# A change to a kernel

A Trainium2 kernel in raw Bass. Each change is traced through the code before it is run; then its result is given, and at the end why.

## The inputs

From the reference program:

~~~python
kernel_name = 'mk_conv_preact_d2_conv_nhwc768_r2_94e408'
~~~

The reference program's inputs, by name, type and shape:

~~~text
x: float32 [4, 32, 32, 384]
L0_conv_in_proj_w: float32 [384, 384]
L0_conv_conv_w: float32 [192, 1, 3, 3]
L0_conv_conv_b: float32 [192]
L0_conv_x_proj_w: float32 [4, 56, 192]
L0_conv_dt_projs_w: float32 [4, 192, 24]
L0_conv_dt_projs_b: float32 [4, 192]
L0_conv_A_logs: float32 [768, 16]
L0_conv_Ds: float32 [768]
L0_conv_out_norm_g: float32 [192]
L0_conv_out_norm_b: float32 [192]
L0_conv_out_proj_w: float32 [384, 192]
L1_conv_w_qkv: float32 [384, 1152]
L1_conv_b_qkv: float32 [1152]
L1_conv_w_proj: float32 [384, 384]
L1_conv_b_proj: float32 [384]
L1_conv_rel_pos_h: float32 [95, 32]
L1_conv_rel_pos_w: float32 [95, 32]
~~~

## The kernel

This version passes the check below. Parts that the changes do not touch are left out, as marked.

~~~python
from contextlib import ExitStack
import concourse.bass as bass
from concourse import mybir
P = 128
B, IMG, C = 4, 32, 384
L = IMG * IMG
CT = C // P
HALF = L // 2
DI, NST, RANK, DIRS = 192, 16, 24, 4
SEQ = DIRS * DI // P
XT = 64
ITEMS = SEQ * NST
NH, HD = 12, 32
HG = P // HD
GROUPS = NH // HG
QB = L // P
STEPS = QB * HG
REL = 2 * IMG - 1
ATT_SCALE = float(HD) ** -0.5
GN_EPS = 1e-5
LN_EPS = 1e-5
SMALL = 2.0 ** -7
DT_AT, EXP_AT, LN_AT, SERIES_AT, SERIES_END_AT, THIRD_AT, PICK_AT, DELTA_AT, DU_AT = 6, 7, 9, 7, 8, 11, 9, 11, 13
C_LAG, ACC_LAG = 3, 5
R3 = 3
A_LOG_MAX = 80.0
TILE_ORDER = [0, 3, 1, 4, 2, 5]
# ... lines 28 to 30 left out
ALU = mybir.AluOpType
ACT = mybir.ActivationFunctionType
AX_X = mybir.AxisListType.X
KEPT = {
# ... lines 35 to 37 left out
SCAN_MATS = {"w_in": (3 * P, C), "w_xdbl": (3 * P, 2 * P), "w_dt": (P, SEQ * P)}
ATT_MATS = {"w_qkv": (3 * P, 3 * C), "cos": (P, L), "sin": (P, L)}
TAIL_MATS = {"w_out": (2 * P, C), "w_proj": (3 * P, C)}
COLS = {
# ... lines 42 to 45 left out
    def __init__(self, sem, per_image, unit=1):
        self.sem, self.per_image, self.unit = sem, per_image, unit
    def after(self, b, n):
        return n * self.unit
def build(nc, x, mats, cols, sel_in, onehot, b_rows, out):
    ctx = ExitStack()
    with ctx:
        def sb(name, shape, dt=F32):
            return ctx.enter_context(nc.sbuf_tensor(name, shape, dt))
        def signal(name, per_image, unit=1):
            return Signal(ctx.enter_context(nc.semaphore(name)), per_image, unit)
        X = sb("residual", [P, CT, L])
        XN = sb("normed", [P, CT, L])
        W = {}
        for name, (rows, width) in (KEPT | TAIL_MATS).items():
            W[name] = sb(name, [min(rows, P), max(rows // P, 1), width])
        COL = {name: sb(name, [P, width]) for name, width in COLS.items()}
        one = sb("one", [P, 1])
        eps = sb("eps", [P, 1])
        a_neg = sb("a_neg", [P, SEQ * NST])
        a_low = sb("a_low", [P, SEQ * NST])
        a_inf = sb("a_inf", [P, SEQ * NST])
        skip_sum = sb("skip_sum", [P, 2])
# ... lines 69 to 78 left out
        arena = sb("arena", [P, M0 * HALF + 34 * L])
        PS = ctx.enter_context(nc.psum_tensor("PS", [P, 8 * HALF], F32))
        def banks(k, n=2):
            return PS[:, k * HALF:(k + n) * HALF]
        PADDED = PS[:, 2 * HALF:2 * HALF + (IMG // 2 + 2) * IMG]
        def place_mats(which, at):
            for name, (rows, width) in which.items():
                k = max(rows // P, 1)
                W[name] = arena[:, at:at + k * width].rearrange("p (k c) -> p k c", k=k)
                at += k * width
            return at
        at = place_mats(SCAN_MATS, 0)
        SEL = arena[0:3 * 2 * NST, at:at + 3 * NST * P // 2].bitcast(BF16).rearrange("p (s c) -> p s c", c=P)
        place_mats(ATT_MATS, 0)
        def from_mats(k, n=1):
            o = M0 * HALF + k * L
            return arena[:, o:o + n * L].rearrange("p (n l) -> p n l", n=n)
        U, YSB, ZS, DTS = from_mats(0, 3), from_mats(3, 3), from_mats(6, 2), from_mats(8)[:, 0, :]
        BCS = from_mats(9, 2).rearrange("p n l -> p (n l)").bitcast(BF16).rearrange("p (g l) -> p g l", g=4)
        DELTA, DU = from_mats(11, 2), from_mats(13, 2)
        SE, SQ3, SR = [from_mats(15 + k)[:, 0, :] for k in range(3)]
        MASK = from_mats(18)[:, 0, 0:L // 4].bitcast(U8)
        R_HC = 4
        HS, DA, BSB, DBU, HC = (from_mats(19, 2), from_mats(21, 3), from_mats(24, R3), from_mats(27, R3),
                                from_mats(30, R_HC))
        CONV = from_mats(19, 2)
        BROWS = from_mats(20)[:, 0, :]
        BCP = from_mats(21, 2).rearrange("p n l -> p (n l)").bitcast(BF16)[:, 0:3 * L].rearrange(
            "p (a l) -> p a l", a=3)
        REST = from_mats(23, 2)
        YF, SQ, RSTD = from_mats(11, 2), from_mats(13, 2), from_mats(15)[:, 0, :]
        QX, KX = from_mats(19, HG), from_mats(23, HG)
        V = from_mats(0, 3).rearrange("p n l -> p (n l)").rearrange("p (t c) -> p t c", t=QB)
        OT = from_mats(3, 3)
        PR = from_mats(6, 2)
        QKC = from_mats(8, 3)
        RELC = from_mats(30, 4).rearrange("p (g a) l -> p g a l", g=2)
        PT = from_mats(11, 8).rearrange("p n l -> p (n l)").rearrange("p (s j t q) -> p s j t q", s=2, j=HG, t=QB)
        RAW = [from_mats(k)[:, 0, h * HALF:(h + 1) * HALF] for k in (27, 17) for h in range(2)]
        RT1, RT2 = [from_mats(28 + k)[:, 0, :].rearrange("p (s l) -> p s l", s=2) for k in range(2)]
        OUT = from_mats(27, 3)
        RT = from_mats(10)[:, 0, :]
# ... lines 121 to 123 left out
        a_exp = ctx.enter_context(nc.semaphore("a_exp"))
        image_done = ctx.enter_context(nc.semaphore("image_done"))
        clearing = ctx.enter_context(nc.semaphore("clearing"))
        image_open = ctx.enter_context(nc.semaphore("image_open"))
# ... lines 128 to 132 left out
        out_stored = ctx.enter_context(nc.semaphore("out_stored"))
        conv_input_done = ctx.enter_context(nc.semaphore("conv_input_done"))
# ... lines 135 to 151 left out
        bc_hi = signal("bc_hi", 1)
        bc_mid = signal("bc_mid", 1)
        bc_split = signal("bc_split", 1)
        bcs_loaded = signal("bcs_loaded", 12, 16)
# ... lines 156 to 158 left out
        dt_full = signal("dt_full", SEQ)
        dt_free = signal("dt_free", SEQ)
        cslot_full = signal("cslot_full", ITEMS)
        soft_e = signal("soft_e", SEQ)
        soft_ln = signal("soft_ln", SEQ)
        soft_q = signal("soft_q", SEQ)
        soft_q2 = signal("soft_q2", SEQ)
# ... lines 166 to 171 left out
        scan_done = signal("scan_done", ITEMS)
        hc_ready = signal("hc_ready", ITEMS)
        acc_done = signal("acc_done", ITEMS)
        y_saved = signal("y_saved", 3)
# ... lines 176 to 211 left out
        dve_step = signal("dve_step", 0)
        act_step = signal("act_step", 0)
        def steps(eng, sig, b):
            count = [0]
            def link(ins):
                count[0] += 1
                ins.then_inc(sig.sem, 1)
                eng.wait_ge(sig.sem, sig.after(b, count[0]))
            return link
        per_image = range(x_loaded.sem.num, act_step.sem.num + 1)
        def leave_image(eng, b):
            eng.sem_inc(image_done, 1)
            eng.wait_ge(image_open, b + 1)
        PREPARED = [(0, "q"), (0, "k"), (1, "q"), (2, "q"), (1, "k"), (2, "k")]
        PLACE = {(0, "q"): 0, (0, "k"): 1, (1, "q"): 0, (2, "q"): 2, (1, "k"): 1, (2, "k"): 1}
        JOBS = [[(kind, n) for kind in ("proj", "turn", "rel") for n in range(4)],
# ... lines 228 to 231 left out
        START = [(m, ()) for m in range(5)] + [(5, (0,)), (6, ()), (7, (1,)), (8, (2,)), (9, (3,)), (10, (4,)),
                                               (11, (5,)), (None, (6, 7))]
        JOB_AT = [{2 + m * 7 // 5: m for m in range(len(JOBS[1]))}, {6 + 4 * m: m for m in range(len(JOBS[2]))}, {}]
        ROPE_FOR, REL_FOR = [4, 10, 12], [4, 12, 12]
        def job_bank(phase, m):
            return 7 if phase else 4 + m % 4
        def last_use(n):
            return n - 4 if n < 6 else n - 2
        LATE = [("sums", 0), ("norm", 0, 0), ("norm", 1, 0), ("sums", 1), ("norm", 0, 1), ("norm", 1, 1),
                ("next",), None, None, ("sums", 2), ("norm", 2, 0), ("proj", 0, 0), ("proj", 1, 0), ("proj", 2, 0)]
        LATE_AT = {2 * m + 2: job for m, job in enumerate(LATE) if job}
        def norm_count(g, h):
            return 2 * h + g + 1 if g < 2 else 5 + h
        N_COLUMNS = len(COLS) + 1
        LATER = [name for name in KEPT if name != "group_mean"]
        N_CONST = len(LATER) + len(TAIL_MATS)
# ... lines 248 to 250 left out
            def load_mats(which, sig):
                for name in which:
                    rows = which[name][0]
                    at = W[name][:, :, :] if name in KEPT or name in TAIL_MATS else W[name]
                    sp.dma_start(at, mats[name].rearrange("(k p) c -> p k c", k=max(rows // P, 1))
                                 ).then_inc(sig.sem, 16)
            def load_scan(i, sig):
                sp.dma_start(XN[:, :, :], x[bass.ds(i, 1), :, :].rearrange("o (k p) l -> p (o k) l", p=P)
                             ).then_inc(sig.sem, 16)
                load_mats(SCAN_MATS, sig)
                sp.dma_start(SEL, sel_in).then_inc(sig.sem, 16)
# ... lines 262 to 296 left out
                def operands(g, j):
                    rows = slice(HD * j, HD * j + HD)
                    return [(QX[0:HD, j, :], QKC[rows, PLACE[g, "q"], :]),
                            (KX[0:HD, j, :], QKC[rows, PLACE[g, "k"], :]),
                            (QX[HD:2 * HD, j, :], RELC[j::HG, g // 2, 0, :]),
                            (QX[2 * HD:3 * HD, j, :], RELC[j::HG, g // 2, 1, :])]
# ... lines 303 to 326 left out
        def _(pe):
            pe.wait_ge(columns.sem, 16 * N_COLUMNS)
            def half_product(dst, h, pairs):
                for k, (lhs, rhs) in enumerate(pairs):
                    last = pe.matmul(dst, lhs, rhs(h), start=(k == 0), stop=(k == len(pairs) - 1))
                return last
            def product(dst, pairs):
                for h in range(2):
                    for k, (lhs, rhs) in enumerate(pairs):
                        last = pe.matmul(dst[:, h * HALF:(h + 1) * HALF], lhs, rhs(h),
                                         start=(k == 0), stop=(k == len(pairs) - 1))
                return last
            def flat(ap):
                return lambda h: ap[:, h * HALF:(h + 1) * HALF]
            def turned(ap):
                return lambda h: ap.rearrange("p (w h) -> p h w", h=IMG)[:, h * (IMG // 2):(h + 1) * (IMG // 2), :]
            def group_stats(ready, done, n, bank):
                pe.wait_ge(ready.sem, n)
                for m in range(CT):
                    near = [k for k in range(CT) if abs(k - m) <= 1]
                    for k in near:
                        last = pe.matmul(PS[:, bank * HALF + 2 * m:bank * HALF + 2 * m + 2],
                                         W["group_mean"][:, k, m * P:(m + 1) * P], mv[:, k, :],
                                         start=(k == near[0]), stop=(k == near[-1]), skip_group_check=True)
                last.then_inc(done.sem, 1)
            group_stats(first_gn[0], first_gn[1], 1, 7)
            pe.wait_ge(xn_first.sem, 1)
            pe.wait_ge(first_mats.sem, first_mats.after(0, len(SCAN_MATS) + 1))
            xn = [flat(XN[:, k, :]) for k in range(CT)]
            def conv_input():
                product(banks(4), [(W["w_in"][:, k, 0:P], xn[k]) for k in range(CT)]).then_inc(conv_input_done, 1)
            conv_input()
            with pe.Fori(0, B) as b:
# ... lines 360 to 370 left out
                def x_proj(which, k):
                    for h in range(2):
                        last = pe.matmul(banks(4 + 2 * which + h, 1), W["w_xdbl"][:, k, which * P:(which + 1) * P],
                                         U[:, k, h * HALF:(h + 1) * HALF], start=(k == 0), stop=(k == 2),
                                         skip_group_check=True)
                    return last
                def dt_product(s):
                    if s:
                        pe.wait_ge(dt_free.sem, dt_free.after(b, s))
                    t = TILE_ORDER[s]
                    product(banks(0), [(W["w_dt"][:, 0, t * P:(t + 1) * P], flat(DTS))]
                            ).then_inc(dt_full.sem, 1)
                def broadcast(dst, i, c):
                    s, n = divmod(i, NST)
                    t = TILE_ORDER[s]
                    return product(dst, [(SEL[:, (t % 3) * NST + n, :], flat(BCS[0:96, 2 * (t // 3) + c, :]))])
                def c_product(i):
                    if i >= 2:
                        pe.wait_ge(hc_ready.sem, hc_ready.after(b, i - 1))
                    broadcast(banks(2 + 2 * (i % 2)), i, 1).then_inc(cslot_full.sem, 1)
                def accumulate(i):
                    pe.wait_ge(hc_ready.sem, hc_ready.after(b, i + 1))
                    pair, k = divmod(i, 2 * NST)
                    if k == 0 and pair:
                        pe.wait_ge(y_saved.sem, y_saved.after(b, pair))
                    for h in range(2):
                        last = pe.matmul(banks(6)[:, h * HALF:(h + 1) * HALF], W["ident"][:, 0, :],
                                         HC[:, i % R_HC, h * HALF:(h + 1) * HALF],
                                         start=(k == 0), stop=(k == 2 * NST - 1), skip_group_check=True)
                    last.then_inc(acc_done.sem, 1)
                pe.wait_ge(z_read.sem, z_read.after(b, 1))
                pe.wait_ge(u_ready.sem, u_ready.after(b, 1))
# ... lines 403 to 411 left out
                pe.wait_ge(consts.sem, 16 * N_CONST)
                pe.wait_ge(bcs_loaded.sem, bcs_loaded.after(b, 12))
                for i in range(ITEMS):
                    s, n = divmod(i, NST)
                    if n == DT_AT - 2 and s < SEQ - 1:
                        dt_product(s + 1)
                    if i >= C_LAG:
                        c_product(i - C_LAG)
                    if i >= ACC_LAG:
                        accumulate(i - ACC_LAG)
                def bank(k, h):
                    return banks(2 * k + h, 1)
                low, high, idn = W["to_low"][:, 0, :], W["to_high"][:, 0, :], W["ident"][:, 0, :]
                def add_sums(dst, h, lhs, rhs, start=False, stop=False):
                    return pe.matmul(dst, lhs, rhs(h), start=start, stop=stop, skip_group_check=True)
                for i in range(ITEMS, ITEMS + ACC_LAG):
                    if i - C_LAG < ITEMS:
                        c_product(i - C_LAG)
                    accumulate(i - ACC_LAG)
                    if i == ITEMS:
                        pe.wait_ge(dt_free.sem, dt_free.after(b, SEQ))
                        for h in range(2):
                            add_sums(bank(0, h), h, idn, flat(YSB[:, 0, :]), start=True)
                    elif i == ITEMS + 1:
                        for h in range(2):
                            add_sums(bank(0, h), h, low, turned(YSB[:, 1, :]))
                    elif i == ITEMS + 2:
                        pe.wait_ge(hc_ready.sem, hc_ready.after(b, ITEMS - 1))
                        for h in range(2):
                            add_sums(bank(1, h)[0:XT, :], h, idn[:, 0:XT], flat(YSB[:, 1, :]), start=True)
                pe.wait_ge(y_saved.sem, y_saved.after(b, 3))
                for h in range(2):
                    add_sums(bank(0, h), h, high, turned(YSB[:, 2, :]), stop=True)
# ... lines 445 to 465 left out
                def value_product(t, k):
                    if t >= 4 and k == 0:
                        pe.wait_ge(v_saved.sem, v_saved.after(b, t - 3))
                    last = pe.matmul(banks(t % 4, 1)[:, 0:C], XN[:, k, t * P:(t + 1) * P],
                                     W["w_qkv"][:, k, 2 * C:3 * C], start=(k == 0), stop=(k == CT - 1))
                    if k == CT - 1:
                        last.then_inc(v_psum.sem, 1)
# ... lines 473 to 510 left out
                def scores(s):
                    g, k = divmod(s, STEPS)
                    qb, j = divmod(k, HG)
                    if qb == 0:
                        pe.wait_ge(head_loaded[j].sem, head_loaded[j].after(b, 4 * (g + 1)))
                    if s >= 2:
                        pe.wait_ge(exp_done.sem, exp_done.after(b, s - 1))
                    product(banks(2 * (s % 2)), [(QX[0:3 * HD, j, qb * P:(qb + 1) * P], flat(KX[0:3 * HD, j, :]))]
                            ).then_inc(s_psum.sem, 1)
                def turn_probs(s):
                    pe.wait_ge(exp_done.sem, exp_done.after(b, s + 1))
                    if s:
                        pe.wait_ge(pt_saved.sem, pt_saved.after(b, s))
                    for t in range(QB):
                        last = pe.transpose(banks(4)[:, t * P:(t + 1) * P], PR[:, s % 2, t * P:(t + 1) * P], idn)
                    last.then_inc(pt_psum.sem, 1)
                def weigh(n):
                    g = n // QB
                    pe.wait_ge(pt_saved.sem, pt_saved.after(b, HG * (n + 1)))
                    if n:
                        pe.wait_ge(o_saved.sem, o_saved.after(b, n))
                    for t in range(QB):
                        for j in range(HG):
                            head = HG * g + j
                            last = pe.matmul(banks(6, 1)[HD * j:HD * j + HD, (n % 2) * P:(n % 2 + 1) * P],
                                             V[:, t, head * HD:(head + 1) * HD], PT[:, n % 2, j, t, :],
                                             start=(t == 0), stop=(t == QB - 1), skip_group_check=True)
                    last.then_inc(o_psum.sem, 1)
# ... lines 539 to 574 left out
                def project(m, ks):
                    for k in ks:
                        last = pe.matmul(banks(m, 1), W["w_proj"][:, k, m * P:(m + 1) * P], OT[:, k, HALF:L],
                                         start=(k == 0), stop=(k == CT - 1), skip_group_check=True)
                    return last
# ... lines 580 to 614 left out
        def _(dve):
            dve.memset(one[:, :], 1.0)
            dve.memset(eps[:, :], LN_EPS)
            dve.wait_ge(columns.sem, 16 * N_COLUMNS)
            dve.tensor_scalar(a_inf[:, :], COL["a_log"][:, :], A_LOG_MAX, -200.0, ALU.is_gt, ALU.mult)
            dve.tensor_scalar(a_low[:, :], COL["a_log"][:, :], A_LOG_MAX, None, ALU.min).then_inc(prep.sem, 1)
            sk = COL["skip"][:, :].rearrange("p (m k) -> p m k", m=2)
            dve.tensor_reduce(skip_sum[:, :], sk, AX_X, ALU.add).then_inc(prep.sem, 1)
            dve.tensor_scalar(bk_scaled[:, :], COL["b_qkv"][:, 3:6], ATT_SCALE, None, ALU.mult).then_inc(prep.sem, 1)
            dve.wait_ge(prep.sem, 4)
            dve.wait_ge(first_x.sem, first_x.after(0, 1))
            def half_stats(src, h):
                for k in range(CT):
                    last = dve.bn_stats(bn[:, k, h, :], src[:, k, h * HALF:(h + 1) * HALF])
                return last
            def group_moments(link, stats):
                for k in range(CT):
                    last = dve.bn_aggr(mv[:, k, :], bn[:, k, :, :])
                link(last)
                link(dve.tensor_tensor(g_tmp[:, :], mv[:, :, 0], mv[:, :, 0], ALU.mult))
                dve.tensor_tensor(mv[:, :, 1], mv[:, :, 1], g_tmp[:, :], ALU.add).then_inc(stats.sem, 1)
            def group_variance(link, psum, var, n, bank):
                dve.wait_ge(psum.sem, n)
                link(dve.tensor_copy(gs[:, :, :], PS[:, bank * HALF:bank * HALF + 2 * CT].rearrange(
                    "p (m t) -> p m t", t=2)))
                link(dve.tensor_tensor(g_tmp[:, :], gs[:, :, 0], gs[:, :, 0], ALU.mult))
                link(dve.tensor_tensor(g_tmp[:, :], gs[:, :, 1], g_tmp[:, :], ALU.subtract))
                dve.tensor_scalar(g_tmp[:, :], g_tmp[:, :], GN_EPS, None, ALU.add).then_inc(var.sem, 1)
            def normalise(rstd, n, src, at=slice(0, L)):
                dve.wait_ge(rstd.sem, n)
                for k in range(CT):
                    last = dve.tensor_scalar(XN[:, k, at], src[:, k, at], gs[:, k, 0:1], g_rstd[:, k:k + 1],
                                             ALU.subtract, ALU.mult)
                return last
# ... lines 649 to 654 left out
            with dve.Fori(0, B) as b:
                link = steps(dve, dve_step, b)
                dve.memset(PADDED[0:XT, 0:IMG], 0.0)
                dve.memset(PADDED[XT:P, (IMG // 2 + 1) * IMG:(IMG // 2 + 2) * IMG], 0.0).then_inc(pads_zero.sem, 1)
                grid = banks(4).rearrange("p (h w) -> p h w", h=IMG)
                padded = PADDED.rearrange("p (h w) -> p h w", w=IMG)
# ... lines 661 to 684 left out
                def soft_series(s):
                    dve.wait_ge(soft_e.sem, soft_e.after(b, s + 1))
                    dve.tensor_scalar(MASK, SE, SMALL, None, ALU.is_lt)
                    dve.scalar_tensor_tensor(out=SQ3, in0=SE, scalar=-1.5, in1=SE, op0=ALU.add,
                                             op1=ALU.mult).then_inc(soft_q2.sem, 1)
                def soft_series_end(s):
                    dve.wait_ge(soft_q2.sem, soft_q2.after(b, s + 1))
                    dve.scalar_tensor_tensor(out=SQ3, in0=SQ3, scalar=3.0, in1=SE, op0=ALU.add,
                                             op1=ALU.mult).then_inc(soft_q.sem, 1)
                def soft_pick(s):
                    dve.wait_ge(soft_ln.sem, soft_ln.after(b, s + 1))
                    dve.wait_ge(soft_q3.sem, soft_q3.after(b, s + 1))
                    dve.copy_predicated(DELTA[:, s % 2, :], MASK, SQ3).then_inc(soft_log.sem, 1)
                def scan(i):
                    s = i // NST
                    dve.wait_ge(da_ready.sem, da_ready.after(b, i + 1))
                    dve.wait_ge(dbu_ready.sem, dbu_ready.after(b, i + 1))
                    if i >= 2:
                        dve.wait_ge(hc_ready.sem, hc_ready.after(b, i - 1))
                    step = 1 if TILE_ORDER[s] < 3 else -1
                    dve.tensor_tensor_scan(HS[:, i % 2, ::step], DA[:, i % 3, ::step], DBU[:, i % R3, ::step],
                                           0.0, ALU.mult, ALU.add).then_inc(scan_done.sem, 1)
                def times_c(i):
                    dve.wait_ge(scan_done.sem, scan_done.after(b, i + 1))
                    dve.wait_ge(cslot_full.sem, cslot_full.after(b, i + 1))
                    if i >= R_HC:
                        dve.wait_ge(acc_done.sem, acc_done.after(b, i - R_HC + 1))
                    dve.tensor_tensor(HC[:, i % R_HC, :], HS[:, i % 2, :], banks(2 + 2 * (i % 2)), ALU.mult
                                      ).then_inc(hc_ready.sem, 1)
                soft_series(0)
                soft_series_end(0)
                dve.wait_ge(soft_q.sem, soft_q.after(b, 1))
                dve.tensor_scalar(SQ3, SQ3, 1.0 / 3.0, None, ALU.mult).then_inc(soft_q3.sem, 1)
                soft_pick(0)
                dve.wait_ge(soft_log.sem, soft_log.after(b, 1))
                dve.tensor_tensor(DELTA[:, 0, :], DELTA[:, 0, :], SR, ALU.add).then_inc(delta_ready.sem, 1)
                dve.wait_ge(delta_ready.sem, delta_ready.after(b, 1))
                dve.tensor_tensor(DU[:, 0, :], DELTA[:, 0, :], U[:, TILE_ORDER[0] % 3, :], ALU.mult
                                  ).then_inc(du_ready.sem, 1)
                dve.wait_ge(du_ready.sem, du_ready.after(b, 1))
                dve.wait_ge(b_loaded[0].sem, b_loaded[0].after(b, b_count(0)))
                dve.tensor_tensor(DBU[:, 0, :], DU[:, 0, :], BSB[:, 0, :], ALU.mult).then_inc(dbu_ready.sem, 1)
                for i in range(ITEMS):
                    s, n = divmod(i, NST)
                    scan(i)
                    if i:
                        times_c(i - 1)
                    if s < SEQ - 1 and n == SERIES_AT:
                        soft_series(s + 1)
                    if s < SEQ - 1 and n == SERIES_END_AT:
                        soft_series_end(s + 1)
                    if s < SEQ - 1 and n == PICK_AT:
                        soft_pick(s + 1)
                times_c(ITEMS - 1)
                def half(h):
                    return slice(h * HALF, (h + 1) * HALF)
                def bank(k, h):
                    return banks(2 * k + h, 1)
                for h in range(2):
# ... lines 744 to 815 left out
                def save_turned(s):
                    n = s // HG
                    dve.wait_ge(pt_psum.sem, pt_psum.after(b, s + 1))
                    if n >= 2:
                        dve.wait_ge(o_psum.sem, o_psum.after(b, n - 1))
                    dve.tensor_copy(PT[:, n % 2, s % HG, :, :], banks(4).rearrange("p (t q) -> p t q", t=QB)
                                    ).then_inc(pt_saved.sem, 1)
# ... lines 823 to 846 left out
                def invert_sums(which):
                    last_step = (2 * STEPS, 2 * STEPS + STEPS // 2, 3 * STEPS)[which]
                    rows = row_sum[:, :, 0:2 * HG] if which == 0 else \
                        row_sum[:, (which - 1) * QB // 2:which * QB // 2, 2 * HG:3 * HG]
                    dve.wait_ge(exp_done.sem, exp_done.after(b, last_step))
                    dve.reciprocal(rows, rows).then_inc(rs_ready.sem, 1)
# ... lines 853 to 885 left out
        def _(act):
            act.wait_ge(columns.sem, 16 * N_COLUMNS)
            act.wait_ge(prep.sem, 1)
            act.activation(a_neg[:, :], a_low[:, :], ACT.Exp).then_inc(a_exp, 1)
            act.wait_ge(a_exp, 1)
            act.mul(a_neg[:, :], a_neg[:, :], -1.0).then_inc(prep.sem, 1)
# ... lines 892 to 895 left out
            act.wait_ge(a_exp, 2)
            act.activation(g_rstd[:, :], g_rstd[:, :], ACT.Exp, scale=-0.5).then_inc(first_gn[3].sem, 1)
            with act.Fori(0, B) as b:
                link = steps(act, act_step, b)
                def by_column(ap):
                    return ap.rearrange("p (h w) -> p w h", h=IMG)
                def grid(ap):
                    return ap.rearrange("p (w h) -> p w h", h=IMG)
                for m, src in ((0, banks(4)), (1, PADDED[:, IMG:(IMG // 2 + 1) * IMG])):
# ... lines 905 to 908 left out
                    act.activation(CONV[:, m, 0:src.shape[1]], src, ACT.Identity, bias=COL["conv_b"][:, m:m + 1],
                                   scale=COL["conv_w"][:, 9 * m + 4:9 * m + 5]).then_inc(centre_done.sem, 1)
                act.wait_ge(conv_done.sem, conv_done.after(b, 1))
                act.activation(U[:, 0, :], CONV[:, 0, :], ACT.Silu).then_inc(u_ready.sem, 1)
                act.wait_ge(z_psum.sem, z_psum.after(b, 1))
                act.activation(ZS[:, 0, :], banks(0), ACT.Silu)
                act.activation(ZS[0:XT, 1, :], banks(6)[0:XT, :], ACT.Silu).then_inc(z_read.sem, 1)
                act.activation(grid(U[XT:P, 1, :]), by_column(CONV[0:XT, 0, :]), ACT.Silu)
                act.activation(grid(U[0:XT, 2, :]), by_column(CONV[XT:P, 0, :]), ACT.Silu)
# ... lines 918 to 925 left out
                act.wait_ge(xdbl_psum.sem, xdbl_psum.after(b, 1))
                act.activation(DTS, banks(4), ACT.Copy).then_inc(dts_saved.sem, 1)
                def soft(s):
                    t = TILE_ORDER[s]
                    act.wait_ge(dt_full.sem, dt_full.after(b, s + 1))
                    bias = COL["dt_b"][:, t:t + 1]
                    if s:
                        act.wait_ge(delta_ready.sem, delta_ready.after(b, s))
                    link(act.activation(SE, banks(0), ACT.Abs, bias=bias))
                    act.activation(SR, banks(0), ACT.Relu, bias=bias).then_inc(dt_free.sem, 1)
                def soft_exp(s):
                    act.activation(SE, SE, ACT.Exp, scale=-1.0).then_inc(soft_e.sem, 1)
                def soft_log1p(s):
                    act.wait_ge(soft_e.sem, soft_e.after(b, s + 1))
                    act.activation(DELTA[:, s % 2, :], SE, ACT.Ln, bias=one[:, 0:1]).then_inc(soft_ln.sem, 1)
                def soft_third(s):
                    act.wait_ge(soft_q.sem, soft_q.after(b, s + 1))
                    act.activation(SQ3, SQ3, ACT.Copy, scale=1.0 / 3.0).then_inc(soft_q3.sem, 1)
                def decay(i):
                    s, n = divmod(i, NST)
                    if i == 0:
                        act.wait_ge(bcs_loaded.sem, bcs_loaded.after(b, 12))
                    if n == 0:
                        act.wait_ge(delta_ready.sem, delta_ready.after(b, s + 1))
                    if i >= 3:
                        act.wait_ge(scan_done.sem, scan_done.after(b, i - 2))
                    at = TILE_ORDER[s] * NST + n
                    act.activation(DA[:, i % 3, :], DELTA[:, s % 2, :], ACT.Exp, bias=a_inf[:, at:at + 1],
                                   scale=a_neg[:, at:at + 1]).then_inc(da_ready.sem, 1)
                act.wait_ge(xdbl_psum.sem, xdbl_psum.after(b, 2))
                act.activation(BROWS, banks(6), ACT.Copy).then_inc(b_saved.sem, 1)
                act.activation(BCP[:, 0, :], banks(6), ACT.Copy).then_inc(bc_hi.sem, 1)
                soft(0)
                soft_exp(0)
                soft_log1p(0)
                for i in range(ITEMS):
                    s, n = divmod(i, NST)
                    decay(i)
                    if n == DT_AT and s < SEQ - 1:
                        soft(s + 1)
                    if n == EXP_AT and s < SEQ - 1:
                        soft_exp(s + 1)
                    if n == LN_AT and s < SEQ - 1:
                        soft_log1p(s + 1)
                    if n == THIRD_AT and s < SEQ - 1:
                        soft_third(s + 1)
                    pair, k = divmod(i, 2 * NST)
                    if (k == ACC_LAG - 1 and pair) or i == ITEMS - 1:
                        done = pair if i != ITEMS - 1 else pair + 1
                        act.wait_ge(acc_done.sem, acc_done.after(b, 2 * NST * done))
                        act.activation(YSB[:, done - 1, :], banks(6), ACT.Copy).then_inc(y_saved.sem, 1)
                def half(h):
                    return slice(h * HALF, (h + 1) * HALF)
                for h in range(2):
                    act.wait_ge(yc_ready.sem, yc_ready.after(b, h + 1))
                    act.activation(SQ[:, 0, half(h)], YF[:, 0, half(h)], ACT.Square)
                    act.activation(SQ[0:XT, 1, half(h)], YF[0:XT, 1, half(h)], ACT.Square).then_inc(sq_ready.sem, 1)
                for h in range(2):
                    act.wait_ge(var_psum.sem, var_psum.after(b, h + 1))
                    link(act.activation(RSTD[:, half(h)], banks(6 + h, 1), ACT.Ln, bias=eps[:, 0:1]))
                    act.activation(RSTD[:, half(h)], RSTD[:, half(h)], ACT.Exp, scale=-0.5).then_inc(rstd_ready.sem, 1)
                def group_rstd(n):
                    act.wait_ge(gn_var.sem, gn_var.after(b, n))
                    link(act.activation(g_rstd[:, :], g_tmp[:, :], ACT.Ln))
                    act.activation(g_rstd[:, :], g_rstd[:, :], ACT.Exp, scale=-0.5).then_inc(gn_rstd.sem, 1)
                group_rstd(1)
                def save_v(t):
                    act.wait_ge(v_psum.sem, v_psum.after(b, t + 1))
                    act.activation(V[:, t, :], banks(t % 4, 1)[:, 0:C], ACT.Copy).then_inc(v_saved.sem, 1)
                def job(phase, m):
                    kind, n = JOBS[phase][m]
                    if kind != "proj":
                        return
                    act.wait_ge(proj_psum.sem, proj_psum.after(b, n + 1))
                    if n >= 4:
                        act.wait_ge(turn_psum.sem, turn_psum.after(b, last_use(n) + 1))
                        act.wait_ge(cos_done.sem, cos_done.after(b, last_use(n) + 1))
                    g, side = PREPARED[n // 2]
                    bias = COL["b_qkv"][:, g:g + 1] if side == "q" else bk_scaled[:, g:g + 1]
                    act.activation(RAW[n if n < 4 else n % 2], banks(job_bank(phase, m), 1), ACT.Identity, bias=bias,
                                   scale=1.0 if side == "q" else ATT_SCALE).then_inc(raw_saved.sem, 1)
                def save_turned(s):
                    n = s // HG
                    act.wait_ge(pt_psum.sem, pt_psum.after(b, s + 1))
                    if n >= 2:
                        act.wait_ge(o_psum.sem, o_psum.after(b, n - 1))
                    act.activation(PT[:, n % 2, s % HG, :, :], banks(4).rearrange("p (t q) -> p t q", t=QB),
                                   ACT.Copy).then_inc(pt_saved.sem, 1)
                def save_sums(n):
                    g, qb = divmod(n, QB)
                    act.wait_ge(o_psum.sem, o_psum.after(b, n + 1))
                    act.activation(OT[:, g, qb * P:(qb + 1) * P], banks(6, 1)[:, (n % 2) * P:(n % 2 + 1) * P],
                                   ACT.Copy).then_inc(o_saved.sem, 1)
                for m, blocks in START:
                    if m is not None:
# ... lines 1021 to 1044 left out
        def _(pool):
            with pool.Fori(0, B) as b:
                def delta(s):
                    pool.wait_ge(soft_log.sem, soft_log.after(b, s + 1))
                    pool.tensor_tensor(DELTA[:, s % 2, :], DELTA[:, s % 2, :], SR, ALU.add
                                       ).then_inc(delta_ready.sem, 1)
                def times_u(s):
                    pool.wait_ge(delta_ready.sem, delta_ready.after(b, s + 1))
                    pool.tensor_tensor(DU[:, s % 2, :], DELTA[:, s % 2, :], U[:, TILE_ORDER[s] % 3, :], ALU.mult
                                       ).then_inc(du_ready.sem, 1)
                pool.wait_ge(dbu_ready.sem, dbu_ready.after(b, 1))
                for i in range(1, ITEMS):
                    s, n = divmod(i, NST)
                    if n == 0:
                        pool.wait_ge(du_ready.sem, du_ready.after(b, s + 1))
                    pool.wait_ge(b_loaded[i % R3].sem, b_loaded[i % R3].after(b, b_count(i)))
                    if i >= R3:
                        pool.wait_ge(scan_done.sem, scan_done.after(b, i - R3 + 1))
                    pool.tensor_tensor(DBU[:, i % R3, :], DU[:, s % 2, :], BSB[:, i % R3, :], ALU.mult
                                       ).then_inc(dbu_ready.sem, 1)
                    if s < SEQ - 1 and n == DELTA_AT:
                        delta(s + 1)
                    if s < SEQ - 1 and n == DU_AT:
                        times_u(s + 1)
                pool.wait_ge(att_loaded.sem, att_loaded.after(b, len(ATT_MATS)))
                for n in range(2 * len(PREPARED)):
                    tensor, h = divmod(n, 2)
                    at = slice(h * HALF, (h + 1) * HALF)
                    pool.wait_ge(raw_saved.sem, raw_saved.after(b, n + 1))
                    pool.tensor_tensor(RT1[:, h, :], RAW[n if n < 4 else n % 2], W["cos"][:, 0, at], ALU.mult
                                       ).then_inc(cos_done.sem, 1)
                    pool.wait_ge(cos_done.sem, cos_done.after(b, n + 1))
                    pool.wait_ge(sin_done.sem, sin_done.after(b, n + 1))
                    if n in (4, 10):
                        for loaded in head_loaded:
                            pool.wait_ge(loaded.sem, loaded.after(b, 4 if n == 4 else 8))
                    pool.tensor_tensor(QKC[:, PLACE[PREPARED[tensor]], at], RT1[:, h, :], RT2[:, h, :], ALU.add
                                       ).then_inc(rope_ready.sem, 1)
                leave_image(pool, b)
def b_parts(t):
    if t % 3 == 1:
        return [(slice(0, XT), 0), (slice(XT, P), 1)]
    return [(slice(0, P), 0 if t % 3 == 0 else 1)]
def b_count(i):
    return sum(len(b_parts(TILE_ORDER[k // NST])) for k in range(i % R3, i + 1, R3))
def kernel(x, L0_conv_in_proj_w, L0_conv_conv_w, L0_conv_conv_b, L0_conv_x_proj_w, L0_conv_dt_projs_w,
# ... lines 1091 to 1098 left out
    def halves(v, twice=False):
        v = np.asarray(v)
        o = np.zeros((P, 2) + v.shape[1:], f)
        o[:, 0] = v[:P]
        o[:XT, 1] = v[P:]
        if twice:
            o[XT:, 1] = v[P:]
        return o
    def tiles(v):
        return np.ascontiguousarray(np.asarray(v).reshape(-1, P).T)
# ... lines 1109 to 1155 left out
    cols["dt_b"] = tiles(np.asarray(L0_conv_dt_projs_b).reshape(-1))
# ... lines 1157 to 1175 left out
    def given(name, a, dtype=f):
        a = np.ascontiguousarray(a, dtype)
        arrays[name] = a
        return nc.dram_tensor(name, a.shape, mybir.dt.from_np(a.dtype), kind="ExternalInput").ap()
# ... lines 1180 to 1184 left out
    out_ap = nc.dram_tensor("out_t", (B, C, L), F32, kind="ExternalOutput").ap()
    b_rows = nc.dram_tensor("b_rows", (4 * NST, L), F32, kind="Internal").ap()
# ... lines 1187 to 1191 left out
~~~

## The check

Each version is built for the chip and then run in the instruction-level simulator with its race detector on. The run must end, and the outputs must be finite and agree with the reference within bounds. A version can fail by a data race, a semaphore race, a deadlock, NaN or inf, wrong values, a read of memory that it has not written, or a refusal by the build. The simulator fills memory that was never written with NaN and refuses most reads of bytes that still belong to an earlier tile.

## Change 1, to the kernel above

~~~diff
--- before.py
+++ after.py
@@ -20,8 +20,7 @@
 GN_EPS = 1e-5
 LN_EPS = 1e-5
 SMALL = 2.0 ** -7
-DT_AT, EXP_AT, LN_AT, SERIES_AT, SERIES_END_AT, THIRD_AT, PICK_AT, DELTA_AT, DU_AT = 6, 7, 9, 7, 8, 11, 9, 11, 13
-C_LAG, ACC_LAG = 3, 5
+DT_AT, ABS_AT, EXP_AT, LN_AT, SERIES_AT, THIRD_AT, PICK_AT, DELTA_AT, DU_AT = 3, 6, 7, 9, 8, 10, 10, 12, 14
 R3 = 3
 A_LOG_MAX = 80.0
 TILE_ORDER = [0, 3, 1, 4, 2, 5]
@@ -62,6 +61,7 @@
         COL = {name: sb(name, [P, width]) for name, width in COLS.items()}
         one = sb("one", [P, 1])
         eps = sb("eps", [P, 1])
+        shift = sb("shift", [P, 1])
         a_neg = sb("a_neg", [P, SEQ * NST])
         a_low = sb("a_low", [P, SEQ * NST])
         a_inf = sb("a_inf", [P, SEQ * NST])
@@ -80,6 +80,7 @@
         PS = ctx.enter_context(nc.psum_tensor("PS", [P, 8 * HALF], F32))
         def banks(k, n=2):
             return PS[:, k * HALF:(k + n) * HALF]
+        C_PSUM, DA, DT_PSUM = banks(2), [banks(4), banks(0)], banks(4)
         PADDED = PS[:, 2 * HALF:2 * HALF + (IMG // 2 + 2) * IMG]
         def place_mats(which, at):
             for name, (rows, width) in which.items():
@@ -97,10 +98,10 @@
         BCS = from_mats(9, 2).rearrange("p n l -> p (n l)").bitcast(BF16).rearrange("p (g l) -> p g l", g=4)
         DELTA, DU = from_mats(11, 2), from_mats(13, 2)
         SE, SQ3, SR = [from_mats(15 + k)[:, 0, :] for k in range(3)]
+        SX = from_mats(23)[:, 0, :]
         MASK = from_mats(18)[:, 0, 0:L // 4].bitcast(U8)
         R_HC = 4
-        HS, DA, BSB, DBU, HC = (from_mats(19, 2), from_mats(21, 3), from_mats(24, R3), from_mats(27, R3),
-                                from_mats(30, R_HC))
+        HS, BSB, DBU, HC = from_mats(19, 2), from_mats(24, R3), from_mats(27, R3), from_mats(30, R_HC)
         CONV = from_mats(19, 2)
         BROWS = from_mats(20)[:, 0, :]
         BCP = from_mats(21, 2).rearrange("p n l -> p (n l)").bitcast(BF16)[:, 0:3 * L].rearrange(
@@ -376,18 +377,18 @@
                     return last
                 def dt_product(s):
                     if s:
-                        pe.wait_ge(dt_free.sem, dt_free.after(b, s))
+                        pe.wait_ge(scan_done.sem, scan_done.after(b, NST * (s - 1) + DT_AT))
                     t = TILE_ORDER[s]
-                    product(banks(0), [(W["w_dt"][:, 0, t * P:(t + 1) * P], flat(DTS))]
+                    product(DT_PSUM, [(W["w_dt"][:, 0, t * P:(t + 1) * P], flat(DTS))]
                             ).then_inc(dt_full.sem, 1)
                 def broadcast(dst, i, c):
                     s, n = divmod(i, NST)
                     t = TILE_ORDER[s]
                     return product(dst, [(SEL[:, (t % 3) * NST + n, :], flat(BCS[0:96, 2 * (t // 3) + c, :]))])
                 def c_product(i):
-                    if i >= 2:
-                        pe.wait_ge(hc_ready.sem, hc_ready.after(b, i - 1))
-                    broadcast(banks(2 + 2 * (i % 2)), i, 1).then_inc(cslot_full.sem, 1)
+                    if i >= 1:
+                        pe.wait_ge(hc_ready.sem, hc_ready.after(b, i))
+                    broadcast(C_PSUM, i, 1).then_inc(cslot_full.sem, 1)
                 def accumulate(i):
                     pe.wait_ge(hc_ready.sem, hc_ready.after(b, i + 1))
                     pair, k = divmod(i, 2 * NST)
@@ -413,32 +414,25 @@
                 pe.wait_ge(bcs_loaded.sem, bcs_loaded.after(b, 12))
                 for i in range(ITEMS):
                     s, n = divmod(i, NST)
-                    if n == DT_AT - 2 and s < SEQ - 1:
+                    if n == DT_AT and s < SEQ - 1:
                         dt_product(s + 1)
-                    if i >= C_LAG:
-                        c_product(i - C_LAG)
-                    if i >= ACC_LAG:
-                        accumulate(i - ACC_LAG)
+                    c_product(i)
+                    if i:
+                        accumulate(i - 1)
                 def bank(k, h):
                     return banks(2 * k + h, 1)
                 low, high, idn = W["to_low"][:, 0, :], W["to_high"][:, 0, :], W["ident"][:, 0, :]
                 def add_sums(dst, h, lhs, rhs, start=False, stop=False):
                     return pe.matmul(dst, lhs, rhs(h), start=start, stop=stop, skip_group_check=True)
-                for i in range(ITEMS, ITEMS + ACC_LAG):
-                    if i - C_LAG < ITEMS:
-                        c_product(i - C_LAG)
-                    accumulate(i - ACC_LAG)
-                    if i == ITEMS:
-                        pe.wait_ge(dt_free.sem, dt_free.after(b, SEQ))
-                        for h in range(2):
-                            add_sums(bank(0, h), h, idn, flat(YSB[:, 0, :]), start=True)
-                    elif i == ITEMS + 1:
-                        for h in range(2):
-                            add_sums(bank(0, h), h, low, turned(YSB[:, 1, :]))
-                    elif i == ITEMS + 2:
-                        pe.wait_ge(hc_ready.sem, hc_ready.after(b, ITEMS - 1))
-                        for h in range(2):
-                            add_sums(bank(1, h)[0:XT, :], h, idn[:, 0:XT], flat(YSB[:, 1, :]), start=True)
+                pe.wait_ge(scan_done.sem, scan_done.after(b, ITEMS))
+                for h in range(2):
+                    add_sums(bank(0, h), h, idn, flat(YSB[:, 0, :]), start=True)
+                for h in range(2):
+                    add_sums(bank(0, h), h, low, turned(YSB[:, 1, :]))
+                accumulate(ITEMS - 1)
+                pe.wait_ge(hc_ready.sem, hc_ready.after(b, ITEMS))
+                for h in range(2):
+                    add_sums(bank(1, h)[0:XT, :], h, idn[:, 0:XT], flat(YSB[:, 1, :]), start=True)
                 pe.wait_ge(y_saved.sem, y_saved.after(b, 3))
                 for h in range(2):
                     add_sums(bank(0, h), h, high, turned(YSB[:, 2, :]), stop=True)
@@ -615,6 +609,7 @@
         def _(dve):
             dve.memset(one[:, :], 1.0)
             dve.memset(eps[:, :], LN_EPS)
+            dve.memset(shift[:, :], -0.75)
             dve.wait_ge(columns.sem, 16 * N_COLUMNS)
             dve.tensor_scalar(a_inf[:, :], COL["a_log"][:, :], A_LOG_MAX, -200.0, ALU.is_gt, ALU.mult)
             dve.tensor_scalar(a_low[:, :], COL["a_log"][:, :], A_LOG_MAX, None, ALU.min).then_inc(prep.sem, 1)
@@ -685,11 +680,8 @@
                 def soft_series(s):
                     dve.wait_ge(soft_e.sem, soft_e.after(b, s + 1))
                     dve.tensor_scalar(MASK, SE, SMALL, None, ALU.is_lt)
-                    dve.scalar_tensor_tensor(out=SQ3, in0=SE, scalar=-1.5, in1=SE, op0=ALU.add,
-                                             op1=ALU.mult).then_inc(soft_q2.sem, 1)
-                def soft_series_end(s):
                     dve.wait_ge(soft_q2.sem, soft_q2.after(b, s + 1))
-                    dve.scalar_tensor_tensor(out=SQ3, in0=SQ3, scalar=3.0, in1=SE, op0=ALU.add,
+                    dve.scalar_tensor_tensor(out=SQ3, in0=SQ3, scalar=2.4375, in1=SE, op0=ALU.add,
                                              op1=ALU.mult).then_inc(soft_q.sem, 1)
                 def soft_pick(s):
                     dve.wait_ge(soft_ln.sem, soft_ln.after(b, s + 1))
@@ -702,17 +694,16 @@
                     if i >= 2:
                         dve.wait_ge(hc_ready.sem, hc_ready.after(b, i - 1))
                     step = 1 if TILE_ORDER[s] < 3 else -1
-                    dve.tensor_tensor_scan(HS[:, i % 2, ::step], DA[:, i % 3, ::step], DBU[:, i % R3, ::step],
+                    dve.tensor_tensor_scan(HS[:, i % 2, ::step], DA[i % 2][:, ::step], DBU[:, i % R3, ::step],
                                            0.0, ALU.mult, ALU.add).then_inc(scan_done.sem, 1)
                 def times_c(i):
                     dve.wait_ge(scan_done.sem, scan_done.after(b, i + 1))
                     dve.wait_ge(cslot_full.sem, cslot_full.after(b, i + 1))
                     if i >= R_HC:
                         dve.wait_ge(acc_done.sem, acc_done.after(b, i - R_HC + 1))
-                    dve.tensor_tensor(HC[:, i % R_HC, :], HS[:, i % 2, :], banks(2 + 2 * (i % 2)), ALU.mult
+                    dve.tensor_tensor(HC[:, i % R_HC, :], HS[:, i % 2, :], C_PSUM, ALU.mult
                                       ).then_inc(hc_ready.sem, 1)
                 soft_series(0)
-                soft_series_end(0)
                 dve.wait_ge(soft_q.sem, soft_q.after(b, 1))
                 dve.tensor_scalar(SQ3, SQ3, 1.0 / 3.0, None, ALU.mult).then_inc(soft_q3.sem, 1)
                 soft_pick(0)
@@ -731,8 +722,6 @@
                         times_c(i - 1)
                     if s < SEQ - 1 and n == SERIES_AT:
                         soft_series(s + 1)
-                    if s < SEQ - 1 and n == SERIES_END_AT:
-                        soft_series_end(s + 1)
                     if s < SEQ - 1 and n == PICK_AT:
                         soft_pick(s + 1)
                 times_c(ITEMS - 1)
@@ -928,13 +917,17 @@
                 def soft(s):
                     t = TILE_ORDER[s]
                     act.wait_ge(dt_full.sem, dt_full.after(b, s + 1))
-                    bias = COL["dt_b"][:, t:t + 1]
                     if s:
                         act.wait_ge(delta_ready.sem, delta_ready.after(b, s))
-                    link(act.activation(SE, banks(0), ACT.Abs, bias=bias))
-                    act.activation(SR, banks(0), ACT.Relu, bias=bias).then_inc(dt_free.sem, 1)
+                    act.activation(SX, DT_PSUM, ACT.Identity, bias=COL["dt_b"][:, t:t + 1]).then_inc(dt_free.sem, 1)
+                def soft_abs(s):
+                    act.wait_ge(dt_free.sem, dt_free.after(b, s + 1))
+                    act.activation(SR, SX, ACT.Relu)
+                    link(act.activation(SE, SX, ACT.Abs))
                 def soft_exp(s):
                     act.activation(SE, SE, ACT.Exp, scale=-1.0).then_inc(soft_e.sem, 1)
+                    act.wait_ge(soft_e.sem, soft_e.after(b, s + 1))
+                    act.activation(SQ3, SE, ACT.Square, bias=shift[:, 0:1]).then_inc(soft_q2.sem, 1)
                 def soft_log1p(s):
                     act.wait_ge(soft_e.sem, soft_e.after(b, s + 1))
                     act.activation(DELTA[:, s % 2, :], SE, ACT.Ln, bias=one[:, 0:1]).then_inc(soft_ln.sem, 1)
@@ -943,37 +936,39 @@
                     act.activation(SQ3, SQ3, ACT.Copy, scale=1.0 / 3.0).then_inc(soft_q3.sem, 1)
                 def decay(i):
                     s, n = divmod(i, NST)
-                    if i == 0:
-                        act.wait_ge(bcs_loaded.sem, bcs_loaded.after(b, 12))
                     if n == 0:
                         act.wait_ge(delta_ready.sem, delta_ready.after(b, s + 1))
-                    if i >= 3:
-                        act.wait_ge(scan_done.sem, scan_done.after(b, i - 2))
+                    if i >= 2:
+                        act.wait_ge(scan_done.sem, scan_done.after(b, i - 1))
                     at = TILE_ORDER[s] * NST + n
-                    act.activation(DA[:, i % 3, :], DELTA[:, s % 2, :], ACT.Exp, bias=a_inf[:, at:at + 1],
+                    act.activation(DA[i % 2], DELTA[:, s % 2, :], ACT.Exp, bias=a_inf[:, at:at + 1],
                                    scale=a_neg[:, at:at + 1]).then_inc(da_ready.sem, 1)
                 act.wait_ge(xdbl_psum.sem, xdbl_psum.after(b, 2))
                 act.activation(BROWS, banks(6), ACT.Copy).then_inc(b_saved.sem, 1)
                 act.activation(BCP[:, 0, :], banks(6), ACT.Copy).then_inc(bc_hi.sem, 1)
                 soft(0)
+                soft_abs(0)
                 soft_exp(0)
                 soft_log1p(0)
                 for i in range(ITEMS):
                     s, n = divmod(i, NST)
+                    if n == DT_AT + 1 and s < SEQ - 1:
+                        soft(s + 1)
                     decay(i)
-                    if n == DT_AT and s < SEQ - 1:
-                        soft(s + 1)
+                    pair, k = divmod(i, 2 * NST)
+                    if k == 2 and pair:
+                        act.wait_ge(acc_done.sem, acc_done.after(b, 2 * NST * pair))
+                        act.activation(YSB[:, pair - 1, :], banks(6), ACT.Copy).then_inc(y_saved.sem, 1)
+                    if n == ABS_AT and s < SEQ - 1:
+                        soft_abs(s + 1)
                     if n == EXP_AT and s < SEQ - 1:
                         soft_exp(s + 1)
                     if n == LN_AT and s < SEQ - 1:
                         soft_log1p(s + 1)
                     if n == THIRD_AT and s < SEQ - 1:
                         soft_third(s + 1)
-                    pair, k = divmod(i, 2 * NST)
-                    if (k == ACC_LAG - 1 and pair) or i == ITEMS - 1:
-                        done = pair if i != ITEMS - 1 else pair + 1
-                        act.wait_ge(acc_done.sem, acc_done.after(b, 2 * NST * done))
-                        act.activation(YSB[:, done - 1, :], banks(6), ACT.Copy).then_inc(y_saved.sem, 1)
+                act.wait_ge(acc_done.sem, acc_done.after(b, ITEMS))
+                act.activation(YSB[:, 2, :], banks(6), ACT.Copy).then_inc(y_saved.sem, 1)
                 def half(h):
                     return slice(h * HALF, (h + 1) * HALF)
                 for h in range(2):
~~~

### Trace

1. The hunks in order.
 - Constants: `DT_AT` 6→3, new `ABS_AT` 6, `THIRD_AT`/`PICK_AT` 10, `DELTA_AT` 12, `DU_AT` 14; `C_LAG`, `ACC_LAG` and `SERIES_END_AT` go.
 - New `shift` column, [P, 1].
 - `C_PSUM` = banks 2-3, `DA` = [banks 4-5, banks 0-1], `DT_PSUM` = banks 4-5.
 - New `SX = from_mats(23)[:, 0, :]`; the SBUF `DA` (slots 21-23) goes.
 - PE: `dt_product` waits on `scan_done`; `c_product(i)` waits `hc_ready` i; the lags and tail are rearranged.
 - DVE: memset of `shift`; the series becomes one step; scan reads `DA[i % 2]`; `times_c` reads `C_PSUM`.
 - ACT: `soft` writes `SX`, `soft_abs` is new, `soft_exp` adds a Square into `SQ3`; `decay` loses `act.wait_ge(bcs_loaded.sem, bcs_loaded.after(b, 12))`; the `YSB` copies move.

2. Schedule constants. DVE runs `soft_series` at n = 8 and ACT `soft_third` at n = 10, followed by `soft_pick` on DVE at n = 10 after scan(16s+10), whose decay is issued before `soft_third`. `soft_third` needs `soft_q` from DVE item 16s+8, which needs nothing later from ACT. Pool runs delta at n = 12 and `times_u` at 14, before the `du_ready` wait of item 16s+16. No cycle appears here.

3. `shift`. Does the Square read it before it is written? `dve.memset(shift[:, :], -0.75)` precedes the DVE instructions that raise `prep`, and ACT waits for `prep` and then much later DVE signals. Its value: (e − 0.75)² + 2.4375 = e² − 1.5e + 3, which times e/3 is e − e²/2 + e³/3. The series is unchanged.

4. `DA` in PSUM, first trips. decay(0) writes banks 4-5 after `soft(0)` read them on ACT; decay(1) writes banks 0-1, last read by the ACT Silu into `ZS`. decay(2) rewrites banks 4-5 after `scan_done` 1, so scan(0) is complete. The scan has one PSUM tensor (`DA`) and one SBUF tensor (`DBU`), and `times_c` one of each. The Trainium skill's PSUM page allows VectorE one tensor input from PSUM, and fp32 writes by ScalarE are legal.

5. `dt_product` against `DA[0]`, s = 0. PE at i = 3 waits `scan_done` ≥ 3, so scan(2), the last even reader, has ended. ACT at i = 4 runs `soft(1)` before decay(4): it waits `dt_full` 2, reads banks 4-5, and decay(4) then overwrites them. decay(3) uses banks 0-1. The middle trip s = 2 has 35, 36 in place of 3, 4 and the same parity. The removed `dt_free` wait in PE is covered, since scan_done 16s+3 comes long after the previous `soft`.

6. `C_PSUM` single slot. c_product(1) waits `hc_ready` 1, so times_c(0) has read banks 2-3. Does a cycle form? DVE runs scan(1), then times_c(0), which needs `cslot_full` 1 from c_product(0), without a lag. PE then runs c_product(1), accumulate(0). DVE scan(2) needs hc_ready 1. It advances.

7. `YSB` boundary at 32. accumulate(31) runs in PE trip 32. accumulate(32) in trip 33 waits `y_saved` 1. ACT copies at i = 34, after decay(34), which needs `scan_done` 33. scan(33) and times_c(32) need c_product(32), already issued; c_product(33) precedes accumulate(32). So ACT arrives, sees `acc_done` 32 and releases PE.

8. The tail. `scan_done` 96 frees banks 0-1 before `add_sums`; YSB tiles 0 and 1 were saved before accumulate(64), which waited `y_saved` 2. accumulate(95) then runs, `hc_ready` 96 frees banks 2-3, and ACT copies bank 6 after `acc_done` 96. It closes.

9. `soft_abs` and the soft buffers. `SR`, `SE` and `SQ3` of the previous tile were read before `delta_ready` s, which `soft(s)` waits on. The read of `SX` is covered by `act.wait_ge(dt_free.sem, dt_free.after(b, s + 1))`; `soft_exp` is covered by `link`, and the Square by its `soft_e` wait. These close.

10. Who else owns the bytes of `SX`? `from_mats(23)` is one L-wide slot. `REST = from_mats(23, 2)` is slots 23-24, so `SX` is exactly `REST[:, 0, :]`. In the old code slot 23 was `DA[:, 2, :]`, and slots 21-22 hold `BCP`; decay(0) waited for all 12 `bcs_loaded` transfers before any `DA` write. The transfers carry the finished split, so that wait covered the split's scratch.

11. What orders `soft(0)` now? ACT runs `BCP[:, 0, :]` with `.then_inc(bc_hi.sem, 1)`, and next `soft(0)`: it waits only `dt_full` 1 (the `if s` wait is skipped) and writes 4 KiB per partition into slot 23. The users of `REST` are in left-out DVE lines; the printed ACT and Pool bodies around this point do not name it. Its name, the `bc_hi`/`bc_mid`/`bc_split` signals and its place beside `BCP` make it the remainder after the high part, formed by DVE once `bc_hi` rises. That is the very moment at which ACT goes on to `soft(0)`.

12. Could `dt_full` 1 imply that the split has ended? dt_product(0) needs `DTS`, saved earlier on ACT, and its target banks 4-5, free after that copy. Its call is left out, but nothing printed ties it to `bc_split`; PE's `bcs_loaded` wait stands just before the item loop. `soft_abs(0)`, `soft_exp(0)` and `soft_log1p(0)` add no wait on the split, and the first is itself a reader of slot 23. The architecture page of the Trainium skill says engines run in parallel and order only through semaphores, so ACT's write and DVE's accesses of slot 23 stand unordered. Besides the race, the remainder or `SX` could be overwritten.

13. Does dropping the `bcs_loaded` wait expose anything else? `BCP` slots 21-22 have no printed new writer in the scan. `HS[:, 1, :]` lies on `BROWS` (slot 20); scan(1) follows `DBU` items that wait for `b_loaded`, loads of rows that come from the `BROWS` store, so that store should be past. It is the lesser concern.

14. Weighing. The PSUM reuse, the counts and the algebra hold. The fault expected first is the unordered write of `SX` over `REST[:, 0, :]` in the first image, at `soft(0)`, before any scan item. The left-out split lines leave some doubt, but the expected failure is a data race in SBUF between ACT and DVE.

Verdict before the run: it fails with a data race (chance of passing: 17 in 100).

### Result

The version failed with a data race.

~~~text
RaceCondition: Single-core race (core 0)
WRITE(arena) without proper synchronization with prior op WRITE(arena) which is Activation instruction #19, but this WRITE is only synchronized with Activation instructions through #18.
Prior Instruction I-5170 : ACT Activation wait:S[dt_full]>=1 out=[dt.float32@arena_set+29696:[[40960, 128], [1, 1024]]] in=[dt.float32@PS_set+2048:[[4096, 128], [1, 1024]], dt.float32@dt_b_set:[[6, 128], [1, 1]], 1, 0] func=ActivationFunctionType.Identity  update:S[dt_free]++1
Current Instruction I-3644 : DVE TensorTensor wait:S[bc_hi]>=1 out=[dt.float32@arena_set+29696:[[40960, 128], [1, 1024]]] in=[dt.float32@PS_set+3072:[[4096, 128], [1, 1024]], dt.bfloat16@arena_set+55296:[[81920, 128], [1, 1024]]] op=AluOpType.subtract  update:S[dve_step]++1
  Fil
~~~

## Trying a fix

Steps 10 and 11 found it: arena offset 29696 is slot 23. Prior I-5170 is ACT's `SX` write, raising `dt_free`; current I-3644 is DVE's subtract on `bc_hi`, likely into `REST`. The removed `bcs_loaded` wait must precede `soft(0)`, since `SX` now reuses that scratch.

~~~diff
--- before.py
+++ after.py
@@ -947,4 +947,5 @@
                 act.activation(BROWS, banks(6), ACT.Copy).then_inc(b_saved.sem, 1)
                 act.activation(BCP[:, 0, :], banks(6), ACT.Copy).then_inc(bc_hi.sem, 1)
+                act.wait_ge(bcs_loaded.sem, bcs_loaded.after(b, 12))
                 soft(0)
                 soft_abs(0)
~~~

All 12 loads are in only after the complete split, so `SX` should come after the last use of `REST`, and the later `HS` writes regain their old cover. ACT has already raised `b_saved` and `bc_hi`, and the split likely precedes `soft_series(0)` on DVE. The new risk is a deadlock, if left-out SP lines make a load wait on the first softplus. A second PSUM race could also appear; passing is likelier. Chance of passing: 85 in 100.

The patched version failed with a data race.

~~~text
RaceCondition: Single-core race (core 0)
WRITE(PS) without proper synchronization with prior op READ(PS) which is Activation instruction #29, but this WRITE is only synchronized with Activation instructions through #27.
Prior Instruction I-5190 : ACT Activation wait:S[delta_ready]>=1 out=[dt.float32@arena_set+29696:[[40960, 128], [1, 1024]]] in=[dt.float32@PS_set+2048:[[4096, 128], [1, 1024]], dt.float32@dt_b_set+3:[[6, 128], [1, 1]], 1, 0] func=ActivationFunctionType.Identity  update:S[dt_free]++1
Current Instruction I-5192 : ACT Activation wait:S[scan_done]>=3 out=[dt.float32@PS_set+2048:[[4096, 128], [1, 1024]]] in=[dt.float32@arena_set+17408:[[40960, 128], [1, 1024]], dt.float32@a_inf_set+4:[[96, 128], [1, 1]], dt.float32@a_neg_set+4:[[96, 128], [1, 1]], 0] func=ActivationFunctionType.Exp  update:S[da_ready]++1
~~~

### A second try, on top of the first

The first race is gone; another one that it hid now shows. Prior I-5190 is `soft(1)`, with `dt_b` column 3, reading `PS` offset 2048, `DT_PSUM`, as Activation #29. Current I-5192 is decay(4), with `a_inf` column 4, writing `DA[0]` at the same offset. Its `scan_done` >= 3 covers Activation only through #27, so queue order alone does not close this write after read. Step 5 took that order as enough. The change set it off by putting `DA[0]` and `DT_PSUM` both on banks 4-5. The `dt_free` wait exists only in `soft_abs`, at n = 6, two items late; for tile 0 it happens to precede decay(0). Every later tile has the same slip at n = 4. Moving the wait to the end of `soft` mends all and still covers the `SX` reads.

~~~diff
--- before.py
+++ after.py
@@ -921,6 +921,6 @@
                         act.wait_ge(delta_ready.sem, delta_ready.after(b, s))
                     act.activation(SX, DT_PSUM, ACT.Identity, bias=COL["dt_b"][:, t:t + 1]).then_inc(dt_free.sem, 1)
+                    act.wait_ge(dt_free.sem, dt_free.after(b, s + 1))
                 def soft_abs(s):
-                    act.wait_ge(dt_free.sem, dt_free.after(b, s + 1))
                     act.activation(SR, SX, ACT.Relu)
                     link(act.activation(SE, SX, ACT.Abs))
~~~

`soft(s)` now ends by waiting for its own `dt_free` count s + 1, raised by the Identity just before, so no cycle arises and decay(16(s - 1) + 4) follows the finished read. PE's next write of banks 4-5 is then covered through `da_ready` and `scan_done`. The other reused buffers trace as closed; what remains is a further fault behind left-out lines, such as the tail's banks. Chance of passing: 83 in 100.

The patched version passed the check.

The last run had both waits. The first wait had already been run alone, and the first message did not come back; the second was not run alone, and nothing was run on a chip. The patched version orders both pairs. Waiting for 12 loads adds more order than the split needs, giving up the first softplus's overlap with them. "must precede `soft(0)`" is too strong: a separate place for `SX` would also do. "All 12 loads are in only after the complete split" rests on left-out lines; passing agrees with it.

## Why change 1 failed

The Trainium skill's architecture page gives the first rule: engines run in parallel and order only through semaphores. Before the change, slot 23 was `DA[:, 2, :]`, first written after `decay(0)` had waited for the loads. A chip could be harmed: `SX` or the remainder may be overwritten (not run).

The second rule comes from the second message: the check wants a wait between an ACT read of PSUM and a later ACT write of the same bytes. Before the change `decay` wrote SBUF, so it never met the softplus's banks. The runs do not show whether a chip would go wrong there.

The trace in hindsight. The forecast was right. Steps 10 and 11 decided it. Step 11 rested on left-out DVE lines and guessed the remainder from names; the message bears it out with a subtract that waits for `bc_hi`. Step 12's doubt about `dt_full` is settled too. Step 4's "last read by the ACT Silu into `ZS`" also leans on left-out lines.

Step 7 is false in "scan(33) and times_c(32) need c_product(32)": scan(33) waits `hc_ready` 32, given by times_c(31), so it needs c_product(31); times_c(32) alone needs c_product(32). Its conclusion is unaffected.

Step 5 passes too quickly over "decay(4) then overwrites them": the second run reported exactly that write, hidden until then by the first fault. So step 14's "The PSUM reuse, the counts and the algebra hold" is false in its first item; the patched version supplies the missing wait. The restored wait now precedes the `HS` writes of step 13's lesser concern as well.

To carry over. When a new buffer takes an arena slot freed by another, list every other view of that slot and check that some wait puts the new first write after the last use of the earlier views. When two uses come to share PSUM banks, look for a wait between each read and the next write, even on one engine.
